# A change to a kernel

A Trainium2 kernel in raw Bass. Each change is traced through the code before it is run; then its result is given, and at the end why.

## The inputs

From the reference program:

~~~python
kernel_name = 'mk_adj_preln_d2_adj_r2_643c5d'
_drawn_inputs = setup_inputs
def setup_inputs(seed: int=0):
    np.random.seed(seed)
    _w = jnp.asarray
    def _rec_inputs():
        import jax
        import jax.numpy as jnp
        _gk = jax.random.key(seed)
        x = -0.000929 + 1 * jax.random.normal(jax.random.fold_in(_gk, 1), (4096, 128), jnp.float32)
        _w = (1.0 + jnp.arange(4096, dtype=jnp.float32)) ** (-0.5)
        _w = _w / _w.mean()
        _pij = jnp.clip(0.00195312 * _w[:, None] * _w[None, :], 0.0, 1.0)
        _a = jax.random.uniform(jax.random.fold_in(_gk, 2), (4096, 4096)) < _pij
        _a = jnp.logical_or(_a, jnp.eye(4096, dtype=bool))
        _af = _a.astype(jnp.float32)
        _af = _af * jax.random.uniform(jax.random.fold_in(_gk, 3), (4096, 4096), jnp.float32, 0.05, 1)
        adj = _af
        return (x, adj)
    x, adj = _rec_inputs()
    def _L0_gnn_setup():
        import jax, jax.numpy as jnp
        import numpy as np
        N, E, D = (4096, 4096, 128)
        key = jax.random.key(seed)
        k1, k2 = jax.random.split(key)
        X = jax.random.normal(k1, (N, D), dtype=jnp.float32)
        H = jax.random.uniform(k2, (N, E), dtype=jnp.float32)
        return {'X': X, 'H': H}
    _L0_gnn_all = _L0_gnn_setup()
    _L0_gnn_in = {k: v for k, v in _L0_gnn_all.items() if k in ()}
    del _L0_gnn_all
    def _L1_gnn_setup():
        import jax, jax.numpy as jnp
        import numpy as np
        N = 8192
        U = 128
        AVG_DEGREE = 32
        key = jax.random.key(seed)
        kx, ka, kw = jax.random.split(key, 3)
        x = jax.random.normal(kx, (N, U), dtype=jnp.float32)
        adj = (jax.random.uniform(ka, (N, N)) < AVG_DEGREE / N).astype(jnp.float32)
        W = jax.random.normal(kw, (U, U), dtype=jnp.float32) * 0.05
        b = jnp.zeros((U,), dtype=jnp.float32)
        return {'x': x, 'adj': adj, 'W': W, 'b': b}
    _L1_gnn_all = _L1_gnn_setup()
    _L1_gnn_in = {k: v for k, v in _L1_gnn_all.items() if k in ('W', 'b')}
    del _L1_gnn_all
    return {'x': x, 'adj': adj, 'L1_gnn_W': _L1_gnn_in['W'], 'L1_gnn_b': _L1_gnn_in['b']}
def setup_inputs(seed=0):
    import zlib
    import numpy as np
    out = dict(_drawn_inputs(seed))
    spreads = {'L1_gnn_b': (0.0, 0.1)}
    factors = {}
    for name, (base, spread) in spreads.items():
        noise = np.random.default_rng([zlib.crc32(name.encode()), seed]).standard_normal(out[name].shape)
        drawn = base * np.exp(spread * noise) if base else spread * noise
        out[name] = jnp.asarray(drawn.astype(out[name].dtype))
    for name, factor in factors.items():
        out[name] = (out[name] * factor).astype(out[name].dtype)
    return out
~~~

## The kernel

This version passes the check below. Lines that stand in the diff are not repeated here, as marked.

~~~python
import concourse.bass as bass
from concourse import mybir
from contextlib import ExitStack
P = 128
N = 4096
NT = N // P
EPS = 1e-5
FLT_MAX = 3.4028234663852886e38
# ... lines 9 to 20 stand in the diff
GB = GROUP // SB
GROUPS = N // GROUP
# ... lines 23 to 29 stand in the diff
RING3 = 3
ORDER = (0, 1, 2, 3, 4, 5, 6, 7, 7, 6, 0, 1, 2, 3, 4, 5)
FIRST = ((0, 0), (0, 1), (0, 2), (1, 0), (1, 1), (1, 2), (0, 3), (1, 3))
# ... lines 33 to 38 stand in the diff
    f32, f32r = mybir.dt.float32, mybir.dt.float32r
    ALU, ACT = mybir.AluOpType, mybir.ActivationFunctionType
    x_tiles = x_in.rearrange("(t p) d -> p t d", p=P)
    adj_tiles = adj.rearrange("(t p) c -> p t c", p=P)
    adj_blocks = adj.rearrange("(t p) c -> p t c", p=SB)
    nodes = "(q b m c) d -> q b c m d"
    x_nodes = x_in.rearrange(nodes, q=QUARTERS, b=P // SB, m=QT, c=SB)
    out_nodes = out.rearrange(nodes, q=QUARTERS, b=P // SB, m=QT, c=SB)
    ctx = ExitStack()
    with ctx:
        def sb(name, shape, dt=f32, into=ctx):
            return into.enter_context(nc.sbuf_tensor(name, shape, dt))
        def ps(name, shape):
            return ctx.enter_context(nc.psum_tensor(name, shape, f32))
        def sem(name):
            return ctx.enter_context(nc.semaphore(name))
        x = sb("x", [P, NT, P])
        ident = sb("ident", [P, P])
        w = sb("w", [P, P])
        bias = sb("bias", [P, P])
        ones = sb("ones", [P, 2])
        consts = sb("consts", [P, 3])
        f2_hi = sb("f2_hi", [P, UC * len(SPLIT3), P], f32r)
        f2_lo = sb("f2_lo", [P, UC * len(SPLIT3), P], f32r)
        f2_w = sb("f2_w", [P, UC * len(WHOLE3), P])
        stats = sb("stats", [P, 16, 6])
        mv = sb("mv", [P, NT, 2])
        norm = sb("norm", [P, 4, NT])
# ... lines 67 to 74 stand in the diff
        msgT = sb("msgT", [P, QC], into=sweep1)
        degs = sb("degs", [P, QC], into=sweep1)
        u = sb("u", [P, QT, P], into=sweep1)
        sweep1.close()
        raw3 = {n: sb(f"raw3_{n}", [P, GB, BC], into=sweep2) for n in (1, 2, 3)}
# ... lines 80 to 89 stand in the diff
        sweep2.close()
        m_ps = ps("m_ps", [P, QC])
        dg = ps("dg", [P, 2, QC])
        tp = ps("tp", [P, 2, 512])
        x_loaded = [sem(f"x_loaded{b}") for b in range(len(HEAD))]
        nodes_loaded = sem("nodes_loaded")
        w_loaded, b_loaded = sem("w_loaded"), sem("b_loaded")
        consts_set, consts_ready = sem("consts_set"), sem("consts_ready")
        raw1_loaded = [sem(f"raw1_loaded{n}") for n in range(RAW1)]
        mv_ready = sem("mv_ready")
        norm_ready = sem("norm_ready")
        h_ready = sem("h_ready")
        h_lo_ready = sem("h_lo_ready")
# ... lines 103 to 109 stand in the diff
        inv_ready = sem("inv_ready")
        u_ready = sem("u_ready")
        relu_done = sem("relu_done")
        h2_ready = sem("h2_ready")
        dve_step, act_step, pool_step = sem("dve_step"), sem("act_step"), sem("pool_step")
# ... lines 115 to 121 stand in the diff
        x1_split, x1_ready = sem("x1_split"), sem("x1_ready")
        silu_done = sem("silu_done")
        y_ready = sem("y_ready")
        y_out = [sem("y_out0"), sem("y_out1")]
        block = ctx.enter_context(nc.Block())
        def whole1(v):
            return v % PAIRS in (WHOLE1_FIRST if v < PAIRS else WHOLE1)
# ... lines 129 to 134 stand in the diff
        def split3(unit):
            return splits3.index(unit)
        def last_unit(n):
            return max(QU * i + QU - 1 for i in range(len(PIECES)) if PIECES[i][0] == n)
        def first_unit(n):
            return min(QU * i for i in range(len(PIECES)) if PIECES[i][0] == n)
        def piece_loads(i):
            return i // RAW3 + (1 if i < SWEEP2 else 0)
        def pair_of(n):
            return n // 2
        def group_after(unit, later):
            ends = [n for n in range(2 * GROUPS) if last_unit(n) == unit - later]
            return ends[0] if ends else None
        def compact(tiles, kind):
            return UC * kind.index(tiles // UC) + tiles % UC
        def split_tiles(q):
            return sum(UC for j in SPLIT3 if j < q * QU)
        def turned_free(eng, unit):
# ... lines 153 to 165 stand in the diff
            n, q = PIECES[i]
            rows = slice(ORDER[n] * GB, (ORDER[n] + 1) * GB)
            raw3_free(eng, i)
            for b in blocks:
                eng.dma_start(raw3[i % RAW3][b * SB:(b + 1) * SB],
                              adj_blocks[:, rows, q * QC + b * BC:q * QC + (b + 1) * BC])\
                   .then_inc(raw3_loaded[i % RAW3], 16)
        def turned_nodes(dst, half=None):
            blocks = slice(0, P // SB) if half is None else slice(2 * half, 2 * half + 2)
            return dst.rearrange("p (m b c) -> p b m c", b=P // SB, c=SB)[:, blocks]
        def natural(src):
            return src.rearrange("p (b m c) -> p b m c", m=QT, c=SB)
        @block.sync
        def _(sp):
            def load1(v):
                q, k = v // PAIRS, v % PAIRS
                if v >= RAW1:
# ... lines 183 to 237 stand in the diff
                    pe.wait_ge(u_ready, 2 * q)
                    for m in range(QT):
                        mm = pe.matmul(tp[:, 1, m:m + 1], degs[:, m * P:(m + 1) * P],
                                       ones[:, 0:1], start=True, stop=True)
                    mm.then_inc(msg_turned, 1)
                    pe.wait_ge(msgT_copied, 2 * q + 2)
                else:
                    pe.wait_ge(inv_ready, q + 1)
                for m in range(QT // 2):
# ... lines 247 to 258 stand in the diff
                    pe.wait_ge(n_copied, n - 1)
                if n == 0 and unit % QU == 0:
                    pe.wait_ge(h2_ready, q + 1)
                if n == GROUPS and unit % QU == 0:
                    pe.wait_ge(x1_ready, q + 1)
                if whole3(unit):
# ... lines 265 to 281 stand in the diff
                for m in range(QT):
                    mm = pe.matmul(m_ps[:, m * P:(m + 1) * P], nT[:, r % 2, m * P:(m + 1) * P], w[:, :],
                                   start=True, stop=True)
# ... lines 285 to 299 stand in the diff
                ended = group_after(unit, 4)
                if ended is not None and ended % 2 == 1:
                    xw(pair_of(ended))
            xw(GROUPS - 1)
        @block.scalar
        def _(act):
            act.dma_start(w[:, :], w_in).then_inc(w_loaded, 16)
            act.dma_start(bias[:, :], b_in.rearrange("(a d) -> a d", a=1).to_broadcast([P, P])).then_inc(b_loaded, 16)
            def relu(dst, src, t):
                return act.activation(dst, src, ACT.Relu, bias=norm[:, 3, t:t + 1], scale=norm[:, 2, t:t + 1])
            def head(b):
                act.wait_ge(norm_ready, b + 1)
                for t in range(*HEAD[b]):
                    if t // 2 in SPLIT_ROWS:
# ... lines 314 to 329 stand in the diff
                act.wait_ge(h2_ready, q)
                for m in range(QT):
                    t = q * QT + m
                    if t // UC in SPLIT3:
                        relu(f2_hi[:, compact(t, SPLIT3)], x[:, t], t)
                        ins = relu(u[:, compact(t, SPLIT3) - split_tiles(q)], x[:, t], t)
                    else:
                        ins = relu(f2_w[:, compact(t, WHOLE3)], x[:, t], t)
                ins.then_inc(relu_done, 1)
            def hi3(unit):
# ... lines 340 to 352 stand in the diff
                               natural(dg[:, 0, (n % 2) * 512:(n % 2 + 1) * 512]), ACT.Copy).then_inc(n_copied, 1)
            def silu(r):
                act.wait_ge(z_ready, r + 1)
                act.activation(zs[:, r % 2], zs[:, r % 2], ACT.Silu).then_inc(silu_done, 1)
            def x1_hi(r):
                act.wait_ge(silu_done, r + 1)
                for mm in range(QU):
                    j, tiles = r * QU + mm, slice(UC * mm, UC * mm + UC)
                    dst = f3_w if j in WHOLE3 else f3_hi
                    at = UC * (WHOLE3 if j in WHOLE3 else SPLIT3).index(j)
                    ins = act.activation(dst[:, at:at + UC], zs[:, r % 2, tiles], ACT.Copy)
                ins.then_inc(x1_split, 1)
            def store(r):
                q = ORDER[2 * r] // 2
# ... lines 367 to 394 stand in the diff
                    relu2(QUARTERS - 1)
                ended = group_after(unit, 4)
                if ended is not None:
                    copy_n(ended)
                ended = group_after(unit, 9)
                if ended is not None and ended % 2 == 1:
                    silu(pair_of(ended))
                    if ended < GROUPS:
                        x1_hi(pair_of(ended))
                ended = group_after(unit, 16)
                if ended is not None and ended % 2 == 1 and ended >= GROUPS:
                    store(pair_of(ended))
            copy_n(2 * GROUPS - 1)
            silu(GROUPS - 1)
            store(GROUPS - 1)
            for r in (0, 1):
                act.wait_ge(y_out[r], 2 * 16 * (P // SB))
        @block.vector
        def _(dve):
            count = [0]
            def step(ins):
                count[0] += 1
                ins.then_inc(dve_step, 1)
                dve.wait_ge(dve_step, count[0])
            def statistics(src, tiles, ready):
                dve.wait_ge(mv_ready, ready)
                for n, t in enumerate(tiles):
                    ins = dve.bn_stats(stats[:, n, :], src[:, t])
                step(ins)
                for n, t in enumerate(tiles):
                    ins = dve.bn_aggr(mv[:, t, :], stats[:, n, :])
                return ins
            def head(b):
                dve.wait_ge(x_loaded[b], 16)
                statistics(h, range(*HEAD[b]), b).then_inc(mv_ready, 1)
            def add_degrees(v):
                src = raw1[:, v % RAW1]
                dve.wait_ge(raw1_loaded[v % RAW1], 16 * (v // RAW1 + 1))
                if v % PAIRS == 0:
                    if v > 0:
                        dve.wait_ge(degs_ready, v // PAIRS)
                    dve.tensor_copy(dg[:, :, :], src).then_inc(deg_added, 1)
                else:
                    dve.wait_ge(deg_added, v)
                    dve.tensor_tensor(dg[:, :, :], src, dg[:, :, :], ALU.add).then_inc(deg_added, 1)
            def sum_degrees(q):
                dve.wait_ge(deg_added, (q + 1) * PAIRS)
                dve.wait_ge(msg_turned, 3 * q)
                total = turned_nodes(degs[:, :])
                step(dve.tensor_copy(total, natural(dg[:, 0, :])))
                dve.tensor_tensor(total, natural(dg[:, 1, :]), total, ALU.add).then_inc(degs_ready, 1)
            def invert(q):
                inv, clamped, finite, inv_deg = (deg[:, n, :] for n in range(4))
                dve.wait_ge(msg_turned, 3 * q + 1)
                step(dve.reciprocal(inv, tp[:, 1, 0:QT]))
                step(dve.tensor_scalar(clamped, inv, -FLT_MAX, FLT_MAX, ALU.max, ALU.min))
                step(dve.tensor_tensor(finite, inv, clamped, ALU.is_equal))
                dve.tensor_tensor(inv_deg, clamped, finite, ALU.mult).then_inc(inv_ready, 1)
            def add_message(q, part):
                dve.wait_ge(msg_turned, 3 * q + 2 + part)
                dve.wait_ge(inv_ready, q + 1)
                if q == 0 and part == 0:
                    dve.wait_ge(nodes_loaded, 16 * QUARTERS * (P // SB))
                for m in range(QT // 2):
                    k = part * (QT // 2) + m
                    row = x[:, q * QT + k, :]
                    ins = dve.scalar_tensor_tensor(out=row, in0=tp[:, part, m * P:(m + 1) * P],
                                                   scalar=deg[:, 3, k:k + 1], in1=row, op0=ALU.mult, op1=ALU.add)
                ins.then_inc(u_ready, 1)
            def node_statistics(q, part):
                dve.wait_ge(u_ready, 2 * q + part + 1)
                k = q * QT + part * (QT // 2)
                ins = statistics(x, range(k, k + QT // 2), len(HEAD) + q)
                if part == 1:
                    ins.then_inc(mv_ready, 1)
            def turn3(unit):
                i, m = unit // QU, unit % QU * UC
                if unit % QU == 0:
                    dve.wait_ge(raw3_loaded[i % RAW3], 16 * (P // SB) * piece_loads(i))
                turned_free(dve, unit)
                src = raw3[i % RAW3][:, :, m * SB:(m + UC) * SB].rearrange("p t (m c) -> p m t c", c=SB)
                dst = turned[:, unit % TURN].rearrange("p m (t r) -> p m t r", r=SB)
                dve.transpose(dst, src).then_inc(t3_done, 1)
            def add_bias(r):
                dve.wait_ge(xw_done, r + 1)
                if r == 0:
                    dve.wait_ge(b_loaded, 16)
                if 2 <= r < QUARTERS + 2:
                    dve.wait_ge(x1_ready, r - 1)
                elif r >= QUARTERS + 2:
                    dve.wait_ge(y_out[r % 2], 16 * (P // SB))
                dve.tensor_tensor(zs[:, r % 2], m_ps[:, :].rearrange("p (t d) -> p t d", d=P),
                                  bias[:, :].rearrange("p (a d) -> p a d", a=1).to_broadcast([P, QT, P]),
                                  ALU.add).then_inc(z_ready, 1)
            def residual(r):
                q = ORDER[2 * r] // 2
                y = zs[:, r % 2]
                dve.wait_ge(silu_done, r + 1)
                dve.tensor_tensor(y, y, x[:, q * QT:(q + 1) * QT, :], ALU.add).then_inc(y_ready, 1)
            head(0)
            head(1)
            for v in range(QUARTERS * PAIRS):
                add_degrees(v)
                if v == 0:
                    head(2)
                q, k = v // PAIRS - 1, v % PAIRS
                if q >= 0:
                    if k == 7:
                        invert(q)
                    if k == 8:
                        add_message(q, 0)
                    if k == 9:
                        node_statistics(q, 0)
                    if k == 11:
                        add_message(q, 1)
                    if k == 12:
# ... lines 511 to 528 stand in the diff
                    add_bias(pair_of(ended))
                ended = group_after(unit, 14)
                if ended is not None and ended % 2 == 1 and ended >= GROUPS:
                    residual(pair_of(ended))
            add_bias(GROUPS - 1)
            residual(GROUPS - 1)
        @block.gpsimd
        def _(pool):
            for n, value in enumerate((EPS, -1.0, -0.5)):
                pool.memset(consts[:, n:n + 1], value)
            pool.memset(ones[:, :], 1.0)
            pool.memset(ident[:, :], 0.0).then_inc(consts_set, 1)
            pool.wait_ge(consts_set, 1)
            pool.affine_select(out=ident[:, :], in_=ident[:, :], compare_op=ALU.not_equal, fill=1.0,
                               base=0, pattern=[[-1, P]], channel_multiplier=1).then_inc(consts_ready, 1)
            def scale_shift(lo, hi, n):
                eps, minus, power = (consts[:, m:m + 1].to_broadcast([P, hi - lo]) for m in range(3))
                pool.wait_ge(mv_ready, n + 1)
                pool.tensor_tensor(norm[:, 0, lo:hi], mv[:, lo:hi, 1], eps, ALU.add)
                pool.tensor_tensor(norm[:, 1, lo:hi], mv[:, lo:hi, 0], minus, ALU.mult).then_inc(pool_step, 1)
                pool.wait_ge(pool_step, 2 * n + 1)
                pool.tensor_tensor(norm[:, 2, lo:hi], norm[:, 0, lo:hi], power, ALU.pow).then_inc(pool_step, 1)
                pool.wait_ge(pool_step, 2 * n + 2)
                pool.tensor_tensor(norm[:, 3, lo:hi], norm[:, 1, lo:hi], norm[:, 2, lo:hi], ALU.mult)\
                    .then_inc(norm_ready, 1)
            def lo_h(k):
                r = 2 * SPLIT_ROWS.index(k)
                pool.wait_ge(h_ready, 2 * k + 2)
# ... lines 557 to 566 stand in the diff
                pool.tensor_tensor(f2_lo[:, tiles], u[:, 0:split_tiles(q + 1) - split_tiles(q)],
                                   f2_hi[:, tiles].bitcast(f32), ALU.subtract).then_inc(h2_ready, 1)
# ... lines 569 to 574 stand in the diff
                pool.wait_ge(x1_split, r + 1)
                split = [mm for mm in range(QU) if r * QU + mm in SPLIT3]
                for mm in split:
                    at = UC * SPLIT3.index(r * QU + mm)
                    ins = pool.tensor_tensor(f3_lo[:, at:at + UC], zs[:, r % 2, UC * mm:UC * mm + UC],
                                             f3_hi[:, at:at + UC].bitcast(f32), ALU.subtract)
                ins.then_inc(x1_ready, 1)
            for b, (lo, hi) in enumerate(HEAD):
                scale_shift(lo, hi, b)
            for v in splits1:
                q, k = v // PAIRS, v % PAIRS
                if q == 0:
                    lo_h(k)
                if v == splits1[len(SPLIT_ROWS) - 3]:
                    for late in SPLIT_ROWS[6:]:
                        lo_h(late)
                lo1(v)
                if q >= 1 and k == 13:
                    scale_shift((q - 1) * QT, q * QT, len(HEAD) + q - 1)
                if q >= 2 and k == 3:
                    lo_h2(q - 2)
            lo_h2(QUARTERS - 2)
            for unit in range(UNITS3):
                if not whole3(unit):
                    lo3(unit)
                if unit == 15:
                    scale_shift((QUARTERS - 1) * QT, NT, len(HEAD) + QUARTERS - 1)
                if unit == 18:
                    lo_h2(QUARTERS - 1)
                ended = group_after(unit, 10)
                if ended is not None and ended % 2 == 1 and ended < GROUPS:
                    lo_x1(pair_of(ended))
_INS = ["x", "adj", "L1_gnn_W", "L1_gnn_b"]
def kernel(**inputs):
    import numpy as _np
    import concourse.bacc as _bacc
    from concourse import mybir as _mybir
    from concourse.bass_utils import run_bass_kernel_spmd as _run
    nc = _bacc.Bacc("TRN2", target_bir_lowering=False, num_devices=1)
    arrays, args = {}, []
    for name in _INS:
        a = _np.ascontiguousarray(inputs[name])
        arrays[f"in_{name}_dram"] = a
        args.append(nc.dram_tensor(f"in_{name}_dram", a.shape, _mybir.dt.from_np(a.dtype), kind="ExternalInput").ap())
    args.append(nc.dram_tensor("out_dram", (N, P), _mybir.dt.float32, kind="ExternalOutput").ap())
    build(nc, *args)
    r = _run(nc, [arrays], core_ids=[0])
    return r.results[0]["out_dram"]
~~~

## The check

Each version is built for the chip and then run in the instruction-level simulator with its race detector on. The run must end, and the outputs must be finite and agree with the reference within bounds. A version can fail by a data race, a semaphore race, a deadlock, NaN or inf, wrong values, a read of memory that it has not written, or a refusal by the build. The simulator fills memory that was never written with NaN and refuses most reads of bytes that still belong to an earlier tile.

## Change 1, to the kernel above

~~~diff
--- before.py
+++ after.py
@@ -9,12 +9,13 @@
 QUARTERS = 4
 QC = N // QUARTERS
 PAIRS = NT // 2
-RAW1 = 4
-RING1 = 3
+RAW1 = 5
+RING1 = 5
 HEAD = ((0, 4), (4, 16), (16, 32))
-WHOLE1 = (0, 2, 4, 7, 9, 11, 14)
-WHOLE1_FIRST = (0, 1, 2, 3, 4, 5, 7, 9, 11, 14)
-SPLIT_ROWS = (6, 8, 10, 12, 13, 15, 1, 3, 5)
+WHOLE1 = (0, 1, 4, 7, 10, 13, 15)
+WHOLE1_FIRST = (0, 1, 2, 3, 4, 5, 7, 10, 13, 15)
+SPLIT_ROWS = (6, 8, 9, 11, 12, 14, 2, 3, 5)
+NODES_FROM = 5
 SB = 32
 BC = QC // (P // SB)
 GROUP = 512
@@ -23,7 +24,7 @@
 UC = 2
 QU = 4
 QT = QU * UC
-WHOLE3 = (0, 3, 6, 8, 11, 14)
+WHOLE3 = (0, 3, 6, 9, 12, 15)
 SPLIT3 = tuple(j for j in range(QUARTERS * QU) if j not in WHOLE3)
 RAW3 = 4
 TURN = 5
@@ -33,6 +34,7 @@
 PIECES = FIRST + tuple((n, q) for n in range(2, 2 * GROUPS) for q in range(QUARTERS))
 SWEEP2 = GROUPS * QUARTERS
 UNITS3 = QU * len(PIECES)
+EARLY3 = (60, 61, 62, 63)
 KEPT = range(SWEEP2, SWEEP2 + RAW3)
 SP_BLOCKS, ACT_BLOCKS = (0, 1), (2, 3)
 def build(nc, x_in, adj, w_in, b_in, out):
@@ -67,8 +69,8 @@
         deg = sb("deg", [P, 5, QT])
         sweep1, sweep2 = ExitStack(), ExitStack()
         raw1 = sb("raw1", [P, RAW1, 2, QC], into=sweep1)
-        a_hi = sb("a_hi", [P, RING1, 2, QC], f32r, into=sweep1)
-        a_lo = sb("a_lo", [P, RING1, 2, QC], f32r, into=sweep1)
+        a_hi = sb("a_hi", [P, RING1, QC], f32r, into=sweep1)
+        a_lo = sb("a_lo", [P, RING1, QC], f32r, into=sweep1)
         h = sb("h", [P, NT, P], into=sweep1)
         h_hi = sb("h_hi", [P, 2 * len(SPLIT_ROWS), P], f32r, into=sweep1)
         h_lo = sb("h_lo", [P, 2 * len(SPLIT_ROWS), P], f32r, into=sweep1)
@@ -80,10 +82,10 @@
         f3_hi = sb("f3_hi", [P, UC * len(SPLIT3), P], f32r, into=sweep2)
         f3_lo = sb("f3_lo", [P, UC * len(SPLIT3), P], f32r, into=sweep2)
         f3_w = sb("f3_w", [P, UC * len(WHOLE3), P], into=sweep2)
+        at_hi = sb("at_hi", [P, RING3, UC, GROUP], f32r, into=sweep2)
+        at_lo = sb("at_lo", [P, RING3, UC, GROUP], f32r, into=sweep2)
         nT = sb("nT", [P, 2, QC], into=sweep2)
         zs = sb("zs", [P, 2, QT, P], into=sweep2)
-        at_hi = sb("at_hi", [P, RING3, UC, GROUP], f32r, into=sweep2)
-        at_lo = sb("at_lo", [P, RING3, UC, GROUP], f32r, into=sweep2)
         gap = sb("gap", [P, 3 * 1024], into=sweep2)
         raw3[0] = sb("raw3_0", [P, GB, BC], into=sweep2)
         turned = sb("turned", [P, TURN, UC, GROUP], into=sweep2)
@@ -103,7 +105,7 @@
         hi1_done, lo1_done = sem("hi1_done"), sem("lo1_done")
         deg_added = sem("deg_added")
         degs_ready = sem("degs_ready")
-        p1_done = sem("p1_done")
+        main1_done, rest1_done = sem("main1_done"), sem("rest1_done")
         half_done = sem("half_done")
         msgT_copied = sem("msgT_copied")
         msg_turned = sem("msg_turned")
@@ -115,7 +117,7 @@
         raw3_loaded = [sem(f"raw3_loaded{n}") for n in range(RAW3)]
         t3_done = sem("t3_done")
         hi3_done, lo3_done = sem("hi3_done"), sem("lo3_done")
-        m3_done = sem("m3_done")
+        main3_done, rest3_done = sem("main3_done"), sem("rest3_done")
         n_copied = sem("n_copied")
         xw_done = sem("xw_done")
         z_ready = sem("z_ready")
@@ -129,6 +131,8 @@
         splits1 = [v for v in range(QUARTERS * PAIRS) if not whole1(v)]
         def split1(v):
             return splits1.index(v)
+        def split_before(v):
+            return sum(s < v for s in splits1)
         def whole3(unit):
             return PIECES[unit // QU][1] * QU + unit % QU in WHOLE3
         splits3 = [unit for unit in range(UNITS3) if not whole3(unit)]
@@ -153,13 +157,15 @@
             back = unit - TURN
             if back >= 0:
                 if whole3(back):
-                    eng.wait_ge(m3_done, back + 1)
+                    eng.wait_ge(main3_done, back + 1)
                 else:
                     eng.wait_ge(lo3_done, split3(back) + 1)
         def raw3_free(eng, i):
             if i in (1, 2, 3):
-                eng.wait_ge(p1_done, 62 if i == 1 else 64)
-                eng.wait_ge(deg_added, 62 if i == 1 else 64)
+                pairs = QUARTERS * PAIRS - (2 if i == 1 else 0)
+                eng.wait_ge(main1_done, pairs)
+                eng.wait_ge(lo1_done, 2 * split_before(pairs))
+                eng.wait_ge(deg_added, pairs)
             elif i >= RAW3:
                 eng.wait_ge(t3_done, QU * (i - RAW3 + 1))
         def load3(eng, i, blocks):
@@ -183,55 +189,73 @@
                     back = v - RAW1
                     sp.wait_ge(deg_added, back + 1)
                     if whole1(back):
-                        sp.wait_ge(p1_done, back + 1)
+                        sp.wait_ge(main1_done, back + 1)
                     else:
-                        sp.wait_ge(lo1_done, split1(back) + 1)
+                        sp.wait_ge(lo1_done, 2 * split1(back) + 2)
                 sp.dma_start(raw1[:, v % RAW1], adj_tiles[:, 2 * k:2 * k + 2, q * QC:(q + 1) * QC])\
                   .then_inc(raw1_loaded[v % RAW1], 16)
             for b, (lo, hi) in enumerate(HEAD):
                 sp.dma_start(h[:, lo:hi], x_tiles[:, lo:hi]).then_inc(x_loaded[b], 16)
                 load1(b)
-            load1(3)
-            for q in range(QUARTERS):
-                for b in range(P // SB):
+            for v in range(len(HEAD), QUARTERS * PAIRS):
+                load1(v)
+                if NODES_FROM <= v < NODES_FROM + QUARTERS * (P // SB):
+                    q, b = (v - NODES_FROM) // (P // SB), (v - NODES_FROM) % (P // SB)
                     sp.dma_start(x[b * SB:(b + 1) * SB, q * QT:(q + 1) * QT], x_nodes[q, b]).then_inc(nodes_loaded, 16)
-            for v in range(RAW1, QUARTERS * PAIRS):
-                load1(v)
-            for i in range(len(PIECES)):
+            for i in range(1, len(PIECES)):
                 if i not in KEPT:
                     load3(sp, i, SP_BLOCKS)
         @block.tensor
         def _(pe):
-            def p1(v):
+            def main1(v, half):
                 q, k = v // PAIRS, v % PAIRS
-                pe.wait_ge(raw1_loaded[v % RAW1], 16 * (v // RAW1 + 1))
-                if not whole1(v):
-                    pe.wait_ge(hi1_done, split1(v) + 1)
-                    pe.wait_ge(h_lo_ready, SPLIT_ROWS.index(k) + 1)
+                cols = slice(half * 512, (half + 1) * 512)
+                acc = m_ps[:, cols]
+                if half == 0:
+                    pe.wait_ge(raw1_loaded[v % RAW1], 16 * (v // RAW1 + 1))
+                    if whole1(v):
+                        pe.wait_ge(h_ready, 2 * k + 2)
+                    else:
+                        pe.wait_ge(h_lo_ready, SPLIT_ROWS.index(k) + 1)
+                if k == 0 and q > 0:
+                    pe.wait_ge(msgT_copied, 2 * (q - 1) + half + 1)
+                for i in range(2):
+                    first = k == 0 and i == 0
+                    if whole1(v):
+                        mm = pe.matmul(acc, h[:, 2 * k + i], raw1[:, v % RAW1, i, cols], start=first, stop=False)
+                    else:
+                        r, s = 2 * SPLIT_ROWS.index(k) + i, 2 * split1(v) + i
+                        if half == 0:
+                            pe.wait_ge(hi1_done, s + 1)
+                        pe.matmul(acc, h_hi[:, r], a_hi[:, s % RING1, cols], start=first, stop=False)
+                        mm = pe.matmul(acc, h_lo[:, r], a_hi[:, s % RING1, cols], start=False, stop=False)
+                if half == 1:
+                    mm.then_inc(main1_done, 1)
+            def rest1(v, half):
+                k = v % PAIRS
+                cols = slice(half * 512, (half + 1) * 512)
+                for i in range(2):
+                    r, s = 2 * SPLIT_ROWS.index(k) + i, 2 * split1(v) + i
+                    if half == 0:
+                        pe.wait_ge(lo1_done, s + 1)
+                    mm = pe.matmul(m_ps[:, cols], h_hi[:, r], a_lo[:, s % RING1, cols], start=False,
+                                   stop=k == PAIRS - 2 and i == 1)
+                if half == 0 and k == PAIRS - 2:
+                    mm.then_inc(half_done, 1)
+                if half == 1:
+                    mm.then_inc(rest1_done, 1)
+            def pair1(v):
+                before = v % PAIRS > 0 and not whole1(v - 1)
+                if v % PAIRS == PAIRS - 1:
+                    for half in range(2):
+                        main1(v, half)
+                        rest1(v - 1, half)
                 else:
-                    pe.wait_ge(h_ready, 2 * k + 2)
-                for half in range(2):
-                    cols = slice(half * 512, (half + 1) * 512)
-                    acc = m_ps[:, cols]
-                    if k == 0 and q > 0:
-                        pe.wait_ge(msgT_copied, 2 * (q - 1) + half + 1)
-                    for i in range(2):
-                        first, last = k == 0 and i == 0, k == PAIRS - 1 and i == 1
-                        if whole1(v):
-                            mm = pe.matmul(acc, h[:, 2 * k + i], raw1[:, v % RAW1, i, cols], start=first, stop=last)
-                        else:
-                            r, s = 2 * SPLIT_ROWS.index(k) + i, split1(v) % RING1
-                            pe.matmul(acc, h_hi[:, r], a_hi[:, s, i, cols], start=first, stop=False)
-                            pe.matmul(acc, h_lo[:, r], a_hi[:, s, i, cols], start=False, stop=False)
-                    if not whole1(v):
-                        pe.wait_ge(lo1_done, split1(v) + 1)
-                        for i in range(2):
-                            r, s = 2 * SPLIT_ROWS.index(k) + i, split1(v) % RING1
-                            mm = pe.matmul(acc, h_hi[:, r], a_lo[:, s, i, cols], start=False,
-                                           stop=k == PAIRS - 1 and i == 1)
-                    if half == 0 and k == PAIRS - 1:
-                        mm.then_inc(half_done, 1)
-                mm.then_inc(p1_done, 1)
+                    main1(v, 0)
+                    main1(v, 1)
+                    if before:
+                        rest1(v - 1, 0)
+                        rest1(v - 1, 1)
             def turn_message(q, part):
                 if part == 0:
                     pe.wait_ge(degs_ready, q + 1)
@@ -247,12 +271,12 @@
                     t = part * (QT // 2) + m
                     mm = pe.transpose(tp[:, part, m * P:(m + 1) * P], msgT[:, t * P:(t + 1) * P], ident[:, :])
                 mm.then_inc(msg_turned, 1)
-            def m3(unit):
+            def main3(unit):
                 n, q = PIECES[unit // QU]
                 j = q * QU + unit % QU
                 f_hi, f_lo, f_w = (f2_hi, f2_lo, f2_w) if n < GROUPS else (f3_hi, f3_lo, f3_w)
                 acc = dg[:, 0, (n % 2) * 512:(n % 2 + 1) * 512]
-                first, last = unit == first_unit(n), unit == last_unit(n)
+                first = unit == first_unit(n)
                 if first and n < 2:
                     pe.wait_ge(degs_ready, QUARTERS)
                 elif first:
@@ -265,17 +289,23 @@
                     pe.wait_ge(t3_done, unit + 1)
                     for c in range(UC):
                         mm = pe.matmul(acc, f_w[:, UC * WHOLE3.index(j) + c], turned[:, unit % TURN, c],
-                                       start=first and c == 0, stop=last and c == UC - 1)
+                                       start=first and c == 0, stop=False)
                 else:
                     s, r = split3(unit) % RING3, UC * SPLIT3.index(j)
                     pe.wait_ge(hi3_done, split3(unit) + 1)
                     for c in range(UC):
                         pe.matmul(acc, f_hi[:, r + c], at_hi[:, s, c], start=first and c == 0, stop=False)
-                        pe.matmul(acc, f_lo[:, r + c], at_hi[:, s, c], start=False, stop=False)
-                    pe.wait_ge(lo3_done, split3(unit) + 1)
-                    for c in range(UC):
-                        mm = pe.matmul(acc, f_hi[:, r + c], at_lo[:, s, c], start=False, stop=last and c == UC - 1)
-                mm.then_inc(m3_done, 1)
+                        mm = pe.matmul(acc, f_lo[:, r + c], at_hi[:, s, c], start=False, stop=False)
+                mm.then_inc(main3_done, 1)
+            def rest3(unit):
+                n, q = PIECES[unit // QU]
+                s, r = split3(unit) % RING3, UC * SPLIT3.index(q * QU + unit % QU)
+                f_hi = f2_hi if n < GROUPS else f3_hi
+                pe.wait_ge(lo3_done, split3(unit) + 1)
+                for c in range(UC):
+                    mm = pe.matmul(dg[:, 0, (n % 2) * 512:(n % 2 + 1) * 512], f_hi[:, r + c], at_lo[:, s, c],
+                                   start=False, stop=unit + 1 == last_unit(n) and c == UC - 1)
+                mm.then_inc(rest3_done, 1)
             def xw(r):
                 pe.wait_ge(n_copied, 2 * r + 2)
                 pe.wait_ge(z_ready, r)
@@ -285,15 +315,17 @@
                 mm.then_inc(xw_done, 1)
             pe.wait_ge(consts_ready, 1)
             for v in range(QUARTERS * PAIRS):
-                p1(v)
+                pair1(v)
                 if v >= PAIRS and v % PAIRS == 2:
                     turn_message(v // PAIRS - 1, 0)
                 if v >= PAIRS and v % PAIRS == 6:
                     turn_message(v // PAIRS - 1, 1)
             pe.wait_ge(w_loaded, 16)
             for unit in range(UNITS3):
-                m3(unit)
-                if unit == 2:
+                main3(unit)
+                if unit > 0 and not whole3(unit - 1):
+                    rest3(unit - 1)
+                if unit == 0:
                     turn_message(QUARTERS - 1, 0)
                 if unit == 6:
                     turn_message(QUARTERS - 1, 1)
@@ -314,16 +346,18 @@
                         relu(h_hi[:, 2 * SPLIT_ROWS.index(t // 2) + t % 2], h[:, t], t)
                     relu(h[:, t], h[:, t], t).then_inc(h_ready, 1)
             def hi1(v):
-                s = split1(v)
                 act.wait_ge(raw1_loaded[v % RAW1], 16 * (v // RAW1 + 1))
-                if s >= RING1:
-                    act.wait_ge(p1_done, splits1[s - RING1] + 1)
-                act.activation(a_hi[:, s % RING1], raw1[:, v % RAW1], ACT.Copy).then_inc(hi1_done, 1)
+                for i in range(2):
+                    s = 2 * split1(v) + i
+                    if s >= RING1:
+                        act.wait_ge(main1_done, splits1[(s - RING1) // 2] + 1)
+                        act.wait_ge(lo1_done, s - RING1 + 1)
+                    act.activation(a_hi[:, s % RING1], raw1[:, v % RAW1, i], ACT.Copy).then_inc(hi1_done, 1)
             def copy_message(q):
                 act.wait_ge(msg_turned, 3 * q)
                 act.wait_ge(half_done, q + 1)
                 act.activation(turned_nodes(msgT[:, :], 0), natural(m_ps[:, 0:512]), ACT.Copy).then_inc(msgT_copied, 1)
-                act.wait_ge(p1_done, (q + 1) * PAIRS)
+                act.wait_ge(rest1_done, split_before((q + 1) * PAIRS))
                 act.activation(turned_nodes(msgT[:, :], 1), natural(m_ps[:, 512:1024]), ACT.Copy).then_inc(msgT_copied, 1)
             def relu2(q):
                 act.wait_ge(norm_ready, len(HEAD) + q + 1)
@@ -340,13 +374,16 @@
                 s = split3(unit)
                 act.wait_ge(t3_done, unit + 1)
                 if s == 0:
-                    act.wait_ge(p1_done, QUARTERS * PAIRS)
+                    act.wait_ge(main1_done, QUARTERS * PAIRS)
+                    act.wait_ge(rest1_done, len(splits1))
                 if s >= RING3:
-                    act.wait_ge(m3_done, splits3[s - RING3] + 1)
+                    act.wait_ge(main3_done, splits3[s - RING3] + 1)
+                    act.wait_ge(lo3_done, s - RING3 + 1)
                 act.activation(at_hi[:, s % RING3], turned[:, unit % TURN], ACT.Copy).then_inc(hi3_done, 1)
             def copy_n(n):
                 r = pair_of(n)
-                act.wait_ge(m3_done, last_unit(n) + 1)
+                act.wait_ge(main3_done, last_unit(n) + 1)
+                act.wait_ge(rest3_done, split3(last_unit(n) - 1) + 1)
                 act.wait_ge(xw_done, r - 1) if r >= 2 else None
                 half = ORDER[n] % 2
                 act.activation(turned_nodes(nT[:, r % 2], half),
@@ -367,28 +404,25 @@
                 act.wait_ge(y_ready, r - QUARTERS + 1)
                 for b in range(P // SB):
                     act.dma_start(out_nodes[q, b], zs[b * SB:(b + 1) * SB, r % 2]).then_inc(y_out[r % 2], 16)
-            head(0)
-            head(1)
-            hi1(splits1[0])
-            head(2)
-            for s, v in enumerate(splits1):
-                if s > 0:
-                    hi1(v)
-                if v >= PAIRS and v % PAIRS == 1:
+            for b in range(len(HEAD)):
+                head(b)
+            for v in splits1:
+                if v >= PAIRS and v == splits1[split_before(v // PAIRS * PAIRS)]:
                     copy_message(v // PAIRS - 1)
-                if v >= 2 * PAIRS and v % PAIRS == 1:
+                hi1(v)
+                if v >= 2 * PAIRS and v == splits1[split_before(v // PAIRS * PAIRS)]:
                     relu2(v // PAIRS - 2)
-                if v // PAIRS == QUARTERS - 1 and v % PAIRS == 8:
-                    load3(act, 0, ACT_BLOCKS)
+                if v // PAIRS == QUARTERS - 1 and v % PAIRS == 6:
+                    load3(act, 0, SP_BLOCKS + ACT_BLOCKS)
             relu2(QUARTERS - 2)
             load3(act, 1, ACT_BLOCKS)
             copy_message(QUARTERS - 1)
-            load3(act, 2, ACT_BLOCKS)
-            load3(act, 3, ACT_BLOCKS)
             for unit in range(UNITS3):
                 if not whole3(unit):
                     hi3(unit)
                 i = unit // QU + RAW3 - 1
+                if unit in (1, 2):
+                    load3(act, unit + 1, ACT_BLOCKS)
                 if unit % QU == 0 and RAW3 <= i < len(PIECES) and i not in KEPT:
                     load3(act, i, ACT_BLOCKS)
                 if unit == 17:
@@ -511,18 +545,20 @@
                         node_statistics(q, 1)
                 if k == PAIRS - 1:
                     sum_degrees(q + 1)
+                if v in EARLY3:
+                    turn3(EARLY3.index(v))
             last = QUARTERS - 1
-            for unit in range(UNITS3):
+            for unit in range(len(EARLY3), UNITS3):
                 turn3(unit)
-                if unit == 8:
+                if unit == 5:
                     invert(last)
-                if unit == 9:
+                if unit == 6:
                     add_message(last, 0)
+                if unit == 7:
+                    node_statistics(last, 0)
                 if unit == 10:
-                    node_statistics(last, 0)
-                if unit == 12:
                     add_message(last, 1)
-                if unit == 13:
+                if unit == 11:
                     node_statistics(last, 1)
                 ended = group_after(unit, 9)
                 if ended is not None and ended % 2 == 1:
@@ -557,10 +593,13 @@
                 pool.tensor_tensor(h_lo[:, r:r + 2], h[:, 2 * k:2 * k + 2], h_hi[:, r:r + 2].bitcast(f32),
                                    ALU.subtract).then_inc(h_lo_ready, 1)
             def lo1(v):
-                s = split1(v)
-                pool.wait_ge(hi1_done, s + 1)
-                pool.tensor_tensor(a_lo[:, s % RING1], raw1[:, v % RAW1], a_hi[:, s % RING1].bitcast(f32),
-                                   ALU.subtract).then_inc(lo1_done, 1)
+                for i in range(2):
+                    s = 2 * split1(v) + i
+                    pool.wait_ge(hi1_done, s + 1)
+                    if s >= RING1:
+                        pool.wait_ge(rest1_done, (s - RING1) // 2 + 1)
+                    pool.tensor_tensor(a_lo[:, s % RING1], raw1[:, v % RAW1, i], a_hi[:, s % RING1].bitcast(f32),
+                                       ALU.subtract).then_inc(lo1_done, 1)
             def lo_h2(q):
                 tiles = slice(split_tiles(q), split_tiles(q + 1))
                 pool.wait_ge(relu_done, q + 1)
@@ -569,6 +608,8 @@
             def lo3(unit):
                 s = split3(unit)
                 pool.wait_ge(hi3_done, s + 1)
+                if s >= RING3:
+                    pool.wait_ge(rest3_done, s - RING3 + 1)
                 pool.tensor_tensor(at_lo[:, s % RING3], turned[:, unit % TURN], at_hi[:, s % RING3].bitcast(f32),
                                    ALU.subtract).then_inc(lo3_done, 1)
             def lo_x1(r):
~~~

### Trace

1. Hunks in order.
 - Constants: RAW1 4→5, RING1 3→5 (now per tile). WHOLE1, WHOLE1_FIRST and SPLIT_ROWS get new members; NODES_FROM is new; WHOLE3 gets new members.
 - EARLY3 names units 60..63 of the DVE loop.
 - a_hi and a_lo become [P, RING1, QC]; at_hi and at_lo move ahead of nT and zs.
 - Semaphores: p1_done becomes main1_done/rest1_done, and m3_done becomes main3_done/rest3_done.
 - split_before is added; turned_free and raw3_free use the new names.
 - SP: load1 waits change, node loads are interleaved, pieces start at 1.
 - PE: p1 splits into main1/rest1/pair1, m3 into main3/rest3; turn_message moves.
 - ACT: hi1 goes per tile, waits in copy_message, hi3 and copy_n change, and so do the main loop's triggers.
 - DVE: turn3 runs early and the tail's triggers move.
 - Pool: lo1 is per tile with a rest1_done wait, and lo3 waits on rest3_done. The Pool main loop is in no hunk.

2. Space. raw1 grows 32768→40960 bytes per partition; a_hi and a_lo each shrink 24576→20480. The net is zero. sweep1 is 40960+20480+20480+16384+9216+9216+4096·3 = 129024. sweep2 before gap is 49152+10240+10240+6144+24576+8192+8192 = 116736; with gap's 12288 it is 129024, so raw3_0 and turned start just past sweep1. An early load of raw3_0 at v=54 and turn3 at v=60 touch no sweep1 bytes.

3. Does raw3_1..3 overwrite live sweep1 data? raw3_1 lies over raw1 slots 0 and 1 (last pairs 60, 61), raw3_2 over slots 2 and 3 (62, 63), raw3_3 over slot 4 and a_hi slots 0 and 1. raw3_free waits for main1_done, lo1_done and deg_added at 62 for i=1 and 64 for the others. `eng.wait_ge(lo1_done, 2 * split_before(pairs))` covers the Pool reads, so these loads are ordered.

4. Sets of split pairs. For v<16: 6, 8, 9, 11, 12, 14. Later quarters: k = 2, 3, 5, 6, 8, 9, 11, 12, 14. SPLIT_ROWS holds nine rows: those six in order, then 2, 3, 5. lo_h runs in that order: six in quarter 0, then at splits1[6] = 18 the late rows. h_lo_ready counts match SPLIT_ROWS.index(k)+1.

5. PE accumulation. k=0 and k=15 are whole everywhere, k=14 is split. pair1(15) issues main1(15,0), rest1(14,0), main1(15,1), rest1(14,1). Each rest1 at k=14 ends with stop, and half_done is put on the last matmul of half 0. The halves are 2 KiB each, so separate banks. The Trainium skill's TensorE page says matmuls start and complete in program order, so rest1_done at split_before((q+1)*PAIRS) also means main1(15,1) has landed. copy_message is therefore ordered, and main1 at k=0 waits on msgT_copied before restarting the bank.

6. Rings. hi1 for s=5 uses slot 0 and waits for main1_done ≥ splits1[0]+1 = 7 and lo1_done ≥ 1. lo1 for s=5 waits for rest1_done ≥ 1. For split number j the waits reach back to j−2, and rest1 of j−2 is issued no later than pair1 of split j−1. No cycle arises among ACT, Pool and PE here.

7. SP. load1(5) waits for deg_added 1 and main1_done 1 (pair 0 is whole). A split back pair, such as load1(11) with back=6, waits for lo1_done 2; PE does not read raw1 for a split pair. Two loads of one slot are never in flight together, since deg_added follows the first. Node loads end after load1(20), and the first reader, add_message(0,0), runs at v=24 behind nodes_loaded 256. Ordered.

8. Triggers keyed on k inside loops over splits1. ACT uses the first split of the quarter (18, 34, 50) and k=6, which is split. Pool's untouched loop is `for v in splits1:` with `if q >= 2 and k == 3: lo_h2(q - 2)` and `if q >= 1 and k == 13: scale_shift((q - 1) * QT, q * QT, len(HEAD) + q - 1)`. k=3 is split, so lo_h2 is still called. Is k=13 split? The old WHOLE1 was (0, 2, 4, 7, 9, 11, 14), which left 13 split. The new one is `WHOLE1 = (0, 1, 4, 7, 10, 13, 15)`, and `whole1` tests `v % PAIRS in (WHOLE1_FIRST if v < PAIRS else WHOLE1)`. So v = 29, 45 and 61 are whole and absent from splits1. The condition is never true.

9. Consequence. scale_shift with n = 3, 4, 5 is never emitted. The only other calls are the three heads (n = 0, 1, 2) and the one at unit 15 with n = 6. norm_ready is incremented only in scale_shift, so it stops at 3 through the whole first sweep.

10. Who waits? ACT at v=34 (first split of quarter 2) does copy_message(1), hi1(34), then relu2(0), since `v >= 2 * PAIRS`. relu2 opens with `act.wait_ge(norm_ready, len(HEAD) + q + 1)` = 4. The value is 3. ACT stops, so hi1(35) is never issued and hi1_done stays at 2·16 = 32 (splits 0..15: six plus nine plus one).

11. Can Pool still get past to unit 15? Pool's lo1(35) waits for hi1_done 33, so it stops before any later code. PE's main1(35) waits for the same count, raw1 stops refilling, DVE's add_degrees starves and SP stalls. Even if Pool reached unit 15, its mv_ready count of 7 would need all four quarters' statistics, and `pool.wait_ge(pool_step, 2 * n + 1)` = 13 would find at most 7. No schedule releases norm_ready.

12. Remaining places, briefly. rest3 stop at unit+1 == last_unit(n): last units have q=3, j=15, which is whole, and j=14 is split, so the final rest3 follows main3 of the last unit. rest3 fits after each split unit. All of that lies behind the stall in any case.

13. Weighing. Nothing before pair 34 shows a race, an unwritten read or an illegal operand. The stall in steps 8 to 11 is certain on every schedule: ACT waits for a fourth norm_ready whose producer was keyed to k == 13, now a whole pair. The forecast is a hang in the third quarter of the first sweep.

Verdict before the run: it deadlocks (chance of passing: 2 in 100).

### Result

The version deadlocked.

~~~text
DeadlockException: Deadlock detected!
simulate(): machine quiescent with 29 timeline(s) still parked — deadlock:
  core 0 I-183: parked on SemWait { wait: SyncWait { sync_type: semaphore, id: 118, ant_name: Some("lo1_done"), wait_mode: sem_ge_imm, wait_value: Some(34), wait_reg: None }, receive_overhead_ns: 0 }
  core 0 I-3148: parked on SemWait { wait: SyncWait { sync_type: semaphore, id: 114, ant_name: Some("norm_ready"), wait_mode: sem_ge_imm, wait_value: Some(4), wait_reg: None }, receive_overhead_ns: 4 }
  core 0 I-4533: parked on SemWait { wait: SyncWait { sync_type: semaphore, id: 108, ant_name: Some("raw1_loaded0"), wait_mode: sem_ge_imm, wait_value: Some(144), wait_reg: None }, receive_overhead_ns: 11 }
  core 0 I-5476: parked on SemWait { wait: SyncWait { sync_type: semaphore, id: 117, ant_name: Some("hi1_done"), wait_mode: sem_ge_imm, wait_value: Some(33), wait_reg: None }, receive_overhead_ns: 8 }
  core 0 I-877: parked on SemWait { wait: SyncWait { sync_type: semaphore, id: 117, ant_name: Some("hi1_done"), wait_mode: sem_ge_imm, wait_value: Some(33), wait_reg: None }, receive_overhead_ns: 29 }
[cut]
~~~

## Trying a fix

Steps 8 to 11 found this. `norm_ready` waiting for 4 is `relu2(0)` at pair 34; `hi1_done` waiting for 33 is the withheld first tile of pair 35. The trigger needs a k that is split and follows `node_statistics(q, 1)` at k == 12: 14.

~~~diff
--- before.py
+++ after.py
@@ -631,5 +631,5 @@
                         lo_h(late)
                 lo1(v)
-                if q >= 1 and k == 13:
+                if q >= 1 and k == 14:
                     scale_shift((q - 1) * QT, q * QT, len(HEAD) + q - 1)
                 if q >= 2 and k == 3:
~~~

Pairs 30, 46 and 62 are split, so scale_shift now runs with n = 3, 4 and 5, and norm_ready reaches 4 before pair 34, 5 before pair 50 and 6 before the last lo_h2. The pool_step counts become consecutive again. Statistics at pairs 28, 44 and 60 precede each call, so no cycle arises. The remaining risk is a fault in the second sweep, which the first stall hid; its ring counts and overlays appear ordered. Chance of passing: 88 in 100.

The patched version passed the check.

The run confirms that the fourth, fifth and sixth `norm_ready` increments were the missing piece; the patched version was not run on a chip. The patch cures the fault and keeps every part of the change. The try's "needs a k that is split and follows" asks too much: the first half is required, while `pool.wait_ge(mv_ready, n + 1)` already orders the call after its statistics, so a k somewhat before 12 would also do. It cannot be arbitrarily early: keyed to k == 3, Pool would wait at pair 19 for the statistics of pair 28, DVE would need pair 26 first, and `load1(26)` waits for the `lo1_done` count of pair 21, which Pool has not reached.

## Why change 1 failed

The rule comes from the code: a wait needs an increment that is actually emitted, so a call keyed to an index must name a member of the set that its loop runs over. Before the change 13 was not in `WHOLE1`, and that alone protected the untouched Pool line. A chip would hang too, since ACT's wait has no producer that can run; not run there.

The trace in hindsight. The forecast was right. Step 8 decided it by testing k = 13 against the new `WHOLE1`, and steps 9 to 11 gave the `norm_ready` and `hi1_done` counts that the message shows. One item of step 1 is false: the 60..63 in `EARLY3` are pairs `v` of the first sweep, not units, and at them `turn3(EARLY3.index(v))` turns units 0..3. Step 2 reads it rightly as turn3 at v = 60, and the verdict does not rest on it. Step 3 gives 62 and 64 for `lo1_done` as well; those are the values of `pairs`, and the expression it quotes makes the `lo1_done` counts 64 and 66. Its conclusion holds.

The space sums (129024 on both sides), the 16 split pairs through v = 34 and the 13-against-7 `pool_step` count in step 11 all recount correctly.

The patched version differs from the failing one by one line, so the ring, overlay and accumulation orders closed in steps 3 and 5 to 7 passed in the simulator, and what step 12 treated briefly passed there as well. The failing run itself shows nothing past the stall.

To carry over. When a tuple that decides loop membership changes, list every literal index test inside loops over that set, untouched engines included, and confirm that each tested value is still a member; a call keyed to a removed value vanishes along with its semaphore increments.
